# A change to a kernel

A Trainium2 kernel in raw Bass. Each change is traced through the code before it is run; then its result is given, and at the end why.

## The inputs

The reference program's inputs, by name, type and shape:

~~~text
x: float32 [8, 512, 512]
ctx_768: float32 [8, 512, 384]
mask_BxS2_bf1: bool [8, 512]
L0_attn_Wq: float32 [512, 1024]
L0_attn_bq: float32 [1024]
L0_attn_Wk: float32 [512, 1024]
L0_attn_bk: float32 [1024]
L0_attn_Wv: float32 [512, 1024]
L0_attn_bv: float32 [1024]
L0_attn_Wo: float32 [1024, 512]
L0_attn_bo: float32 [512]
L0_xattn_Wq: float32 [512, 512]
L0_xattn_Wk: float32 [384, 512]
L0_xattn_Wv: float32 [384, 512]
L0_xattn_Wo: float32 [512, 512]
L0_ffn_w_gate: float32 [1536, 512]
L0_ffn_w_up: float32 [1536, 512]
L0_ffn_w_down: float32 [512, 1536]
~~~

## The kernel

This version passes the check below. Parts that the changes do not touch are left out, as marked.

~~~python
from contextlib import ExitStack
import concourse.bass as bass
from concourse import mybir
F32 = mybir.dt.float32
F32R = mybir.dt.float32r
I16 = mybir.dt.int16
U16 = mybir.dt.uint16
U8 = mybir.dt.uint8
ALU = mybir.AluOpType
ACT = mybir.ActivationFunctionType
AX_X = mybir.AxisListType.X
AX_XY = mybir.AxisListType.XY
RMAX = bass.bass_isa.ReduceOp.max
P = 128
B, S, D, CD = 8, 512, 512, 384
T = B * S
DK = D // P
CK = CD // P
NT = S // P
NH = 16
HB = B // 2
HD = 64
HP = NH // 2
XD = D // NH
XG = D // P
FF = 1536
FT = FF // P
# ... lines 28 to 32 left out
ONES = 3
# ... lines 34 to 38 left out
    def sb(self, name, shape, dt=F32):
        return self.ctx.enter_context(self.nc.sbuf_tensor(f"{self.tag}_{name}", shape, dt))
    def ps(self, name, shape, dt=F32):
        return self.ctx.enter_context(self.nc.psum_tensor(f"{self.tag}_{name}", shape, dt))
    def sem(self, name):
        self.sems.append(self.nc.alloc_semaphore(f"{self.tag}_{name}"))
        return self.sems[-1]
# ... lines 46 to 48 left out
def f32(ap):
    return ap.bitcast(F32)
def self_attention_stage(nc, env):
    ident, mhalf = env["ident"], env["minus_half"]
    o_raw, wsp, xd, x1d = env["o_raw"], env["w_split"], env["x"], env["x1"]
# ... lines 54 to 56 left out
    N = B * HP
    LAST = N - HP
    DONE = LAST // HP * NT
    U = 8
# ... lines 61 to 66 left out
    with ExitStack() as ctx:
        sp = Space(nc, ctx, "sa")
        w_raw = sp.sb("w_raw", [P, 3, DK, P])
# ... lines 70 to 78 left out
        xh = sp.sb("xh", [P, 2, DK, S], F32R)
        xl = sp.sb("xl", [P, 2, DK, S], F32R)
# ... lines 81 to 91 left out
        ex = sp.sb("ex", [P, U, S])
# ... lines 93 to 96 left out
        osb = sp.sb("osb", [HD, 2, S])
        on = sp.sb("on", [P, 2, S])
# ... lines 99 to 114 left out
        pj = sp.ps("pj", [P, 2, S])
        st = sp.ps("st", [P, 2, S])
        tr = sp.ps("tr", [P, 2, S])
        ov = sp.ps("ov", [P, S])
# ... lines 119 to 121 left out
        zeroed = sp.sem("zeroed")
        w_in = sp.sem("w_in")
        act_w = sp.sem("act_w")
        dve_w = sp.sem("dve_w")
        w_out = sp.sem("w_out")
        w_back = [sp.sem(f"w_back{i}") for i in range(2)]
        wo_in = sp.sem("wo_in")
        act_wo = sp.sem("act_wo")
        dve_wo = sp.sem("dve_wo")
# ... lines 131 to 136 left out
        dve_xl = sp.sem("dve_xl")
# ... lines 138 to 158 left out
        act_ov = sp.sem("act_ov")
# ... lines 160 to 194 left out
        tail_acc = [pj[:, 0], pj[:, 1], ms[:, :], st[:, 0]]
        tail_x = [xb[:, 0], xb[:, 1], x1[:, 0], x1[:, 1]]
        tail_norm = [xm[:, :], xr[:, 0], xr[:, 1], on[:, 0]]
        tail_turn = [tr[:, 0], tr[:, 1], st[:, 1], ov[:, :]]
        tail_xo = [xo[:, 0], xo[:, 1], oh[:, 0:DK], oh[:, DK:2 * DK]]
# ... lines 200 to 205 stand in the diff
        def out_tile(s, late):
            b, i = s // HP - 1, s % HP - 2 - late
            return NT * b + i if 0 <= i < NT and 0 <= b < B - 1 else None
        def keys_at(s):
            return 3 if out_tile(s, 0) is None else 4
        def queries_at(s):
            return 5 if out_tile(s, 0) is None else 6
        def slots(first=-U):
            return ((G, G // U, G % U) for G in range(first, U * N + U))
        @block.sync
        def _(e):
            def load_raw(n):
                if n:
                    e.wait_ge(dve_w, 3 * n)
                for m in range(3):
                    e.dma_start(w_raw[:, m], weights[m][n]).then_inc(w_in, 16)
            def load_out_weights(k):
                if k:
                    e.wait_ge(dve_wo, k)
                e.dma_start(wo_raw[:, :], env["Wo"][k * P:(k + 1) * P, :]).then_inc(wo_in, 16)
            def store_split(n):
                e.wait_ge(act_w, 3 * n + 3)
                e.wait_ge(dve_w, 3 * n + 3)
                e.dma_start(wsp[n], f32(w[:, n % 2])).then_inc(w_out, 16)
            def load_split(n):
                e.wait_ge(pe_v, n - 1)
                e.wait_ge(w_out, 16 * min(HP, n - 1))
                e.dma_start(f32(w[:, n % 2]), wsp[n % HP]).then_inc(w_back[n % 2], 16)
            def load_x(j):
                if j >= 2:
                    e.wait_ge(dve_xn, j - 1)
                e.dma_start(xr[:, j % 2], xd[rows(j)]).then_inc(xr_in[j % 2], 16)
# ... lines 238 to 263 left out
            def store_transposed(j):
                e.wait_ge(act_xo, j + 1)
                e.dma_start(env["xn2_hi"][:, :, rows(j)], f32(xo[:, j % 2])).then_inc(xo_out[j % 2], 16)
                e.wait_ge(dve_xo, j + 1)
                e.dma_start(env["xn2_lo"][:, :, rows(j)], f32(xol[:, j % 2])).then_inc(xo_out[j % 2], 16)
# ... lines 269 to 275 left out
            for i in range(2, NT):
                load_x(i)
            load_raw(1)
# ... lines 279 to 286 stand in the diff
                    load_heads(out_tile(s, -1))
                if t == 2 and out_tile(s, -1) is not None:
                    load_residual(out_tile(s, -1))
                if t == 3 and norm_tile(s, -1) is not None:
                    load_x(norm_tile(s, -1))
# ... lines 292 to 294 left out
                if t == 6 and out_tile(s, 0) is not None:
                    store_residual(out_tile(s, 0))
                if t == 7 and 0 < s <= LAST:
                    store_heads(s - 1)
# ... lines 299 to 310 stand in the diff
                e.dma_start(x1d[at], tail_x[i]).then_inc(tail_out, 16)
                e.wait_ge(act_tt, i + 1)
                e.dma_start(env["xn2_hi"][:, :, at], f32(tail_xo[i])).then_inc(tail_out, 16)
                e.wait_ge(dve_tt, i + 1)
                e.dma_start(env["xn2_lo"][:, :, at], f32(tail_xol[i])).then_inc(tail_out, 16)
            for i in range(2):
                e.wait_ge(on_out[i], 16 * (LAST // 2))
                e.wait_ge(x1_out[i], 16 * (DONE // 2))
                e.wait_ge(xo_out[i], 32 * (DONE // 2))
            e.wait_ge(tail_out, 16 * 3 * NT)
            e.wait_ge(w_out, 16 * HP)
        @block.scalar
        def _(e):
            def split_weights(n, m):
                e.wait_ge(w_in, 48 * n + 48)
                if n >= 2:
                    e.wait_ge(pe_v, n - 1)
                nc.scalar.activation(w[:, n % 2, m, 0], w_raw[:, m], ACT.Copy,
                                     scale=SCALE if m == QM else 1.0).then_inc(act_w, 1)
            def split_out_weights(k):
                e.wait_ge(wo_in, 16 * k + 16)
                nc.scalar.activation(wo_hi[:, k], wo_raw[:, :], ACT.Copy).then_inc(act_wo, 1)
            def transposed_x(j):
                b, i = j // NT, j % NT
                e.wait_ge(pe_xt, j + 1)
                nc.scalar.activation(xh[:, b % 2, :, rows(i)], ms[:, :].rearrange("p (k t) -> p k t", t=P),
                                     ACT.Copy).then_inc(act_xh, 1)
# ... lines 338 to 345 left out
            def value(n):
# ... lines 347 to 349 left out
                nc.scalar.activation(vt[:, :], pj[:, 0], ACT.Copy).then_inc(act_vt, 1)
# ... lines 351 to 395 left out
            nc.scalar.activation(bias[:, 0], b_raw[:, 0], ACT.Copy).then_inc(b_set, 1)
            nc.scalar.activation(bias[:, 1], b_raw[:, 1], ACT.Copy, scale=SCALE).then_inc(b_set, 1)
# ... lines 398 to 404 left out
            for G, s, t in slots():
# ... lines 406 to 413 left out
                if t == 5 and out_tile(s, 1) is not None:
                    transposed_out(out_tile(s, 1))
                if t == 7 and norm_tile(s, 0) is not None:
                    transposed_x(norm_tile(s, 0))
                if 0 <= G - TR < U * N:
# ... lines 419 to 426 stand in the diff
                if t == 4 and out_tile(s, -1) is not None:
                    high_heads(out_tile(s, -1))
                if t == queries_at(s) and s + 1 < N:
# ... lines 430 to 437 stand in the diff
                    tail_heads(HP - 2)
# ... lines 439 to 442 left out
        def _(e):
            def split_weights(n, m):
                e.wait_ge(act_w, 3 * n + m + 1)
                if m == QM:
                    nc.vector.scalar_tensor_tensor(w[:, n % 2, m, 1], w_raw[:, m], SCALE, f32(w[:, n % 2, m, 0]),
                                                   ALU.mult, ALU.subtract).then_inc(dve_w, 1)
                else:
                    nc.vector.tensor_tensor(w[:, n % 2, m, 1], w_raw[:, m], f32(w[:, n % 2, m, 0]),
                                            ALU.subtract).then_inc(dve_w, 1)
            def split_out_weights(k):
                e.wait_ge(act_wo, k + 1)
                nc.vector.tensor_tensor(wo_lo[:, k], wo_raw[:, :], f32(wo_hi[:, k]), ALU.subtract).then_inc(dve_wo, 1)
# ... lines 455 to 572 left out
            for G, s, t in slots():
# ... lines 574 to 592 left out
                if t == 7 and s + 1 < N and out_tile(s, 0) is None:
                    low_query(s + 1, 1)
                if t == 0 and 0 <= s < N and out_tile(s - 1, 0) is not None:
                    low_query(s, 1)
                if 0 <= G - TR < U * N:
# ... lines 598 to 605 stand in the diff
                    out_normalised(out_tile(s, 1))
                if t == 3 and norm_tile(s, 0) is not None:
                    normalised(norm_tile(s, 0))
                if t == 4 and out_tile(s, 0) is not None:
# ... lines 610 to 617 stand in the diff
            for i in range(NT + 2):
# ... lines 619 to 627 left out
        def _(e):
# ... lines 629 to 638 left out
            def low_heads(j):
                e.wait_ge(act_oh, j + 1)
                nc.gpsimd.tensor_tensor(ol[:, :, :], o[:, :, :], f32(oh[:, :, :]), ALU.subtract).then_inc(pool_ol, 1)
# ... lines 642 to 679 left out
        def _(e):
# ... lines 681 to 702 left out
            def projection(n, m, bank):
                b = n // HP
                passes = [(part, xx) for part, xx in ((0, xh), (1, xh), (0, xl))]
                for i, (part, xx) in enumerate(passes):
                    for k in range(DK):
                        yield nc.tensor.matmul(pj[:, bank], w[:, n % 2, m, part, k], xx[:, b % 2, k],
                                               start=(i == 0 and k == 0), stop=(i == 2 and k == DK - 1))
# ... lines 710 to 749 left out
            def turn(v):
                first, kt = v - v % NT, v % NT
# ... lines 752 to 853 left out
def output_stage(nc, env, name):
    ident, mhalf = env["ident"], env["minus_half"]
    final = name == "c"
    KT = CTX_TILES if final else HP
# ... lines 858 to 866 left out
    RING = 4
    LW = 2
# ... lines 869 to 872 left out
    with ExitStack() as ctx:
        sp = Space(nc, ctx, f"{name}p")
        w_raw = sp.sb("w_raw", [P, 2, LW, D])
        w_hi = sp.sb("w_hi", [P, KT, D], F32R)
        w_lo = sp.sb("w_lo", [P, KT, D], F32R)
# ... lines 878 to 909 left out
        w_in = [sp.sem(f"w_in{i}") for i in range(2)]
        act_w = sp.sem("act_w")
        dve_w = sp.sem("dve_w")
# ... lines 913 to 929 left out
        dve_xl = sp.sem("dve_xl")
# ... lines 931 to 937 left out
        def load_o(e, n):
            c, k, g = n % RING, n % KT, n // KT
            at = slice(g * S, (g + 1) * S)
# ... lines 941 to 1011 left out
        def _(e):
# ... lines 1013 to 1027 left out
            def store_transposed(g):
                at = slice(g * S, (g + 1) * S)
# ... lines 1030 to 1058 left out
        def _(e):
# ... lines 1060 to 1092 left out
            def low_or_maximum(j):
                g, t = j // NT, j % NT
                cols = slice(t * P, (t + 1) * P)
# ... lines 1096 to 1142 left out
        def _(e):
# ... lines 1144 to 1149 left out
            def product(i):
                g, t = i // NT, i % NT
                cols = slice(t * P, (t + 1) * P)
# ... lines 1153 to 1186 left out
def mask_stage(nc, env):
    with ExitStack() as ctx:
        sp = Space(nc, ctx, "mk")
# ... lines 1190 to 1204 left out
        def _(e):
# ... lines 1206 to 1208 left out
            nc.vector.tensor_scalar(mask_n[:, :], mask_f[:, :], 1.0, BIG, ALU.subtract, ALU.mult).then_inc(mask_done, 1)
def cross_attention_stage(nc, env):
    ident, ident_r = env["ident"], env["ident_r"]
    c_raw, c_sums = env["c_raw"], env["c_sums"]
    SCALE = XD ** -0.5
    HS = 4
    U = HS * NT
    N = B * XG
    LM, LA, AV = 2, 8, 3
    EX, EL, RING = 4, 3, 3
    VW = 2 * XD + 2
    MR = 3 * XD
# ... lines 1221 to 1233 stand in the diff
        xq = sp.sb("xq", [P, 2, DK, S], F32R)
        xc = sp.sb("xc", [P, 2, CK, S], F32R)
# ... lines 1236 to 1241 left out
        q4 = sp.sb("q4", [P, RING, HS, S], F32R)
        k4 = sp.sb("k4", [P, RING, HS, S], F32R)
        vc = sp.sb("vc", [P, 2, NT, NH, VW], F32R)
        ex = sp.sb("ex", [P, EX, S])
        eh = sp.sb("eh", [P, EL, S], F32R)
# ... lines 1247 to 1264 stand in the diff
        dve_cl = sp.sem("dve_cl")
# ... lines 1266 to 1283 left out
        high_done = {x: sp.sem(f"{x}_eh") for x in ("act", "dve", "pool")}
# ... lines 1285 to 1291 stand in the diff
        def columns(tile, n):
            if CK <= n < 2 * CK:
                return tile
            return tile.rearrange("p (g j d) -> p g d j", j=HS, d=XD)
        def split_columns(tile, n):
            if CK <= n < 2 * CK:
                return tile
            return tile.rearrange("p (g d j) -> p g d j", j=HS, d=XD)
# ... lines 1300 to 1313 left out
        @block.sync
# ... lines 1315 to 1334 stand in the diff
                e.dma_start(maskb[:, :], env["mask_f"][b:b + 1, :].partition_broadcast(P)).then_inc(maskb_in, 16)
            def stack(n, tile, src, part):
                e.dma_start(f32(tile[part * XD:(part + 1) * XD, n % RING]), f32(src[:, :])
                            ).then_inc(stacked[n % RING], 16)
            def stack_keys(n):
# ... lines 1340 to 1342 left out
                e.dma_start(f32(k4[MR:MR + 1, r]), env["mask_n"][n // XG:n // XG + 1, :].partition_broadcast(HS)).then_inc(stacked[r], 16)
# ... lines 1344 to 1358 left out
            def outputs(n, j):
# ... lines 1360 to 1388 stand in the diff
                    stack_keys(n)
                    stack_queries(n)
# ... lines 1391 to 1403 stand in the diff
                e.wait_ge(pe_ct, j + 1)
                nc.scalar.activation(xc[:, 0, :, cols(j % NT)], ms[:, 0:CD].rearrange("p (k t) -> p k t", t=P),
                                     ACT.Copy).then_inc(act_ch, 1)
            def high_key(n):
# ... lines 1408 to 1410 left out
                nc.scalar.activation(kh[:, :], km[:, :], ACT.Copy).then_inc(act_kh, 1)
            def high_query(n):
                e.wait_ge(pe_q, n + 1)
                nc.scalar.activation(qh[:, :], pj[:, 1], ACT.Copy).then_inc(act_qh, 1)
            def high_value(j):
                b, kt = j // NT, j % NT
                e.wait_ge(pe_v, j + 1)
                nc.scalar.activation(vc[:, b % 2, kt, :, 0:XD], ms[:, :].rearrange("p (h d) -> p h d", d=XD),
                                     ACT.Copy).then_inc(act_vh, 1)
            def max_row(n):
# ... lines 1421 to 1423 left out
                nc.scalar.activation(mrow[:, :], ms[0:HS, :], ACT.Copy).then_inc(act_mr, 1)
            def exponent(a):
# ... lines 1426 to 1433 stand in the diff
                    return
                e.wait_ge(act_ex, a + 1)
                if a >= EL:
                    e.wait_ge(pe_av, a - EL + 1)
# ... lines 1438 to 1451 stand in the diff
                if j is not None:
# ... lines 1453 to 1473 left out
        def _(e):
            def low_context(j):
                e.wait_ge(act_ch, j + 1)
                at = (slice(None), slice(None), cols(j % NT))
                nc.vector.tensor_tensor(xc[:, 1][at], ms[:, 0:CD].rearrange("p (k t) -> p k t", t=P),
                                        f32(xc[:, 0][at]), ALU.subtract).then_inc(dve_cl, 1)
# ... lines 1480 to 1485 left out
            def low_query(n):
# ... lines 1487 to 1489 left out
                nc.vector.tensor_tensor(ql[:, :], pj[:, 1], f32(qh[:, :]), ALU.subtract).then_inc(dve_ql, 1)
            def low_value(j):
                b, kt = j // NT, j % NT
                e.wait_ge(act_vh, j + 1)
                nc.vector.tensor_tensor(vc[:, b % 2, kt, :, XD:2 * XD], ms[:, :].rearrange("p (h d) -> p h d", d=XD),
                                        f32(vc[:, b % 2, kt, :, 0:XD]), ALU.subtract).then_inc(dve_vl, 1)
# ... lines 1496 to 1500 left out
            def high_exponent(a):
# ... lines 1502 to 1506 left out
                nc.vector.tensor_copy(eh[:, a % EL], ex[:, a % EX]).then_inc(high_done["dve"], 1)
            def low_exponent(a):
                if LOW[a % 8] != "dve":
                    return
                wait_high(e, a)
# ... lines 1512 to 1523 stand in the diff
                if 0 <= m < U * N:
                    maximum(m)
                if t == 11 and value_tile(s, 0) is not None:
                    low_value(value_tile(s, 0))
                if t == 0 and value_tile(s - 1, 1) is not None:
# ... lines 1529 to 1541 left out
        def _(e):
            def low_key(n):
# ... lines 1544 to 1546 left out
                nc.gpsimd.tensor_tensor(kl[:, :], km[:, :], f32(kh[:, :]), ALU.subtract).then_inc(pool_kl, 1)
# ... lines 1548 to 1555 left out
            def low_exponent(a):
# ... lines 1557 to 1559 left out
                nc.gpsimd.tensor_tensor(el[:, a % EL], ex[:, a % EX], f32(eh[:, a % EL]),
# ... lines 1561 to 1567 stand in the diff
                if 0 <= a - 1 < U * N:
# ... lines 1569 to 1574 left out
        def _(e):
# ... lines 1576 to 1583 left out
            def transpose_context(j):
                bank_free()
                e.wait_ge(cr_in[j % NT], 16 * (j // NT) + 16)
                if j % NT == 0 and j:
                    e.wait_ge(pe_k, XG * (j // NT))
                    e.wait_ge(pe_v, j)
                for k in range(CK):
# ... lines 1591 to 1624 stand in the diff
                        yield nc.tensor.matmul(ms[:, :], xc[:, part, k, cols(kt)], w[:, CK + k],
                                               start=(i == 0 and k == 0), stop=(i == 2 and k == CK - 1))
# ... lines 1627 to 1651 left out
            def product(a):
# ... lines 1653 to 1655 left out
                if kt == 0:
                    e.wait_ge(dve_vl, NT * b + NT)
                    if a:
                        e.wait_ge(act_ov, a // NT)
                values = vc[:, b % 2, kt, HS * g + h]
                nc.tensor.matmul(ov[0:VW, :], values, eh[:, a % EL], start=(kt == 0), stop=False)
# ... lines 1662 to 1667 stand in the diff
                if 0 <= G - LA < U * N:
# ... lines 1669 to 1701 left out
        self.columns = columns
# ... lines 1703 to 1756 left out
def gate_up_stage(nc, env):
# ... lines 1758 to 1762 left out
    PIECES = T // W2
    BANKS = 4
    ROUNDS = 2 * FT
    AHEAD = 3
    with ExitStack() as ctx:
        sp = Space(nc, ctx, "gu")
        xh = sp.sb("xh", [P, DK, T], F32R)
        xl = sp.sb("xl", [P, DK, T], F32R)
        qi = sp.sb("qi", [P, 2, DK, S], I16)
        w_raw = sp.sb("w_raw", [P, 2, D])
        wd = sp.sb("wd", [P, 2, D])
        w_hi = sp.sb("w_hi", [P, 2, DK, P], F32R)
        w_lo = sp.sb("w_lo", [P, 2, DK, P], F32R)
        ev = sp.sb("ev", [P, 2, HALF])
        g_buf = sp.sb("g", [P, PIECES, W2])
        gq = sp.sb("gq", [P, 2, W2], I16)
# ... lines 1779 to 1792 stand in the diff
        act_wh = sp.sem("act_wh")
# ... lines 1794 to 1796 left out
        dve_mx = sp.sem("dve_mx")
# ... lines 1798 to 1803 stand in the diff
        dve_gs = sp.sem("dve_gs")
        dve_sm = sp.sem("dve_sm")
        g_out = [sp.sem(f"g_out{i}") for i in range(PIECES)]
        deq = Dequant(nc, sp, D, dve_q)
# ... lines 1808 to 1815 stand in the diff
        def _(e):
            def load_weights(r):
                if r >= 2:
                    e.wait_ge(dve_q, deq.STEPS * (r - 1))
                e.dma_start(w_raw[:, r % 2], weights[r // FT][r % FT]).then_inc(w_in[r % 2], 16)
# ... lines 1821 to 1828 stand in the diff
                e.wait_ge(dve_sm, PIECES * j + n + 1)
                e.dma_start(gate_at(j, n), g_buf[:, n]).then_inc(g_out[n], 16)
# ... lines 1831 to 1836 left out
            for b in range(B):
                e.dma_start(f32(xh[tokens(b)]), env["xn3"][tokens(b)]).then_inc(x_in[b], 16)
# ... lines 1839 to 1850 left out
            for h in range(2):
                e.wait_ge(out[h], 16 * ROUNDS)
# ... lines 1853 to 1855 left out
        def _(e):
# ... lines 1857 to 1861 left out
            def product(r, b):
                if B * r + b >= BANKS:
                    e.wait_ge(act_ev, B * r + b - BANKS + 1)
# ... lines 1865 to 1874 stand in the diff
                last.then_inc(pe_acc, 1)
            transposes(0)
            for r in range(ROUNDS):
# ... lines 1878 to 1884 stand in the diff
        def _(e):
            def high_weights(r):
                e.wait_ge(pe_tr, r + 1)
                nc.scalar.activation(w_hi[:, r % 2], pt[:, r % 2], ACT.Copy).then_inc(act_wh, 1)
# ... lines 1889 to 1898 stand in the diff
                    e.wait_ge(out[h], 16 * r)
                    e.wait_ge(dve_mx, 2 * (r - 1) + h + 1)
                e.wait_ge(pe_acc, B * r + b + 1)
                nc.scalar.activation(ev[:, h, c * S:(c + 1) * S], acc[:, b % BANKS], ACT.Copy,
# ... lines 1903 to 1913 left out
            for r in range(ROUNDS):
                if r == FT:
                    g_scale.wait(e)
                for b in range(B):
# ... lines 1918 to 1933 stand in the diff
            def weights_tile(r):
                e.wait_ge(w_in[r % 2], 16 * (r // 2) + 16)
                if r >= 2:
                    e.wait_ge(pe_tr, r - 1)
                deq.tile(e, w_raw[:, r % 2], wd[:, r % 2], r % 2, deq.STEPS * r)
            def low_weights(r):
                e.wait_ge(act_wh, r + 1)
# ... lines 1941 to 1950 stand in the diff
                e.wait_ge(act_xh, b + 1)
                nc.vector.tensor_tensor(xl[tokens(b)], qi[:, b % 2], f32(xh[tokens(b)]), ALU.subtract).then_inc(dve_xl, 1)
            def quantise_gate(j, n):
                e.wait_ge(g_in[n], 16 * j + 16)
                nc.vector.tensor_scalar(gq[:, n % 2], g_buf[:, n], gsc.inverse[:, 0:1], None,
# ... lines 1956 to 1966 left out
            def maxima(r, h):
                sc = usc if r >= FT else gsc
                at = 2 * (r % FT) + h
                e.wait_ge(act_ev, B * r + HB * (h + 1))
                nc.vector.tensor_reduce(sc.partial[:, at:at + 1], ev[:, h], AX_X, ALU.max,
# ... lines 1972 to 1992 stand in the diff
# ... lines 1993 to 1996 left out
                if j >= 0:
# ... lines 1998 to 2008 stand in the diff
                    silu(j, 3)
                maxima(r, 1)
def multiply_down_stage(nc, env):
    ssc, usc, osc = env["silu_scale"], env["up_scale"], env["prod_scale"]
    W = 2 * S
    PIECES = T // W
# ... lines 2015 to 2019 left out
    RING, QR, DR = 4, 4, 4
# ... lines 2021 to 2024 left out
    with ExitStack() as ctx:
        sp = Space(nc, ctx, "md")
        w_hi = sp.sb("w_hi", [P, FT, D], F32R)
        w_lo = sp.sb("w_lo", [P, FT, D], F32R)
# ... lines 2029 to 2036 left out
        w_raw = sp.sb("w_raw", [P, 2, FF])
# ... lines 2038 to 2051 left out
        w_in = [sp.sem(f"w_in{i}") for i in range(2)]
# ... lines 2053 to 2069 left out
        def columns(j, q):
            return (slice(None), slice(4 * q, 4 * q + 4), slice(j * P, (j + 1) * P))
        @block.sync
        def _(e):
            def load(m):
                j, at = m // PIECES, slice(m % PIECES * W, (m % PIECES + 1) * W)
# ... lines 2076 to 2079 left out
            def load_weights(j):
                if j >= 2:
                    e.wait_ge(dve_q, deq.STEPS * (j - 1))
                e.dma_start(w_raw[:, j % 2], w[j]).then_inc(w_in[j % 2], 16)
            def load_chunk(i):
                g, k = i // FT, i % FT
                at = slice(g * S, (g + 1) * S)
# ... lines 2087 to 2156 left out
        def _(e):
            def low_weights(j, q):
                e.wait_ge(act_wh, QUADS * j + q + 1)
                nc.vector.tensor_tensor(w_lo[columns(j, q)], turned[:, q].rearrange("p (k o) -> p k o", o=P),
                                        f32(w_hi[columns(j, q)]), ALU.subtract).then_inc(dve_wl, 1)
# ... lines 2162 to 2218 left out
        def _(e):
# ... lines 2220 to 2229 left out
            def product(i):
# ... lines 2231 to 2234 left out
                for t in range(NT):
                    cols = slice(t * P, (t + 1) * P)
# ... lines 2237 to 2247 left out
    sp = Space(nc, ctx, "top")
    env["ident"] = ident = sp.sb("ident", [P, P])
    env["ident_r"] = ident_r = sp.sb("ident_r", [P, P], F32R)
    env["minus_half"] = mhalf = sp.sb("minus_half", [P, 8])
    for name, columns in (("x", T // P), ("gate", 2 * FT), ("up", 2 * FT), ("silu", 4 * FT), ("prod", 4 * FT)):
# ... lines 2253 to 2276 left out
    env = dict(zip(_ENV, args))
# ... lines 2278 to 2286 left out
        env[name] = nc.dram_tensor(name, shape, F32, kind="Internal").ap()
# ... lines 2288 to 2312 left out
~~~

## The check

Each version is built for the chip and then run in the instruction-level simulator with its race detector on. The run must end, and the outputs must be finite and agree with the reference within bounds. A version can fail by a data race, a semaphore race, a deadlock, NaN or inf, wrong values, a read of memory that it has not written, or a refusal by the build. The simulator fills memory that was never written with NaN and refuses most reads of bytes that still belong to an earlier tile.

## Change 1, to the kernel above

~~~diff
--- before.py
+++ after.py
@@ -200,6 +200,9 @@
         tail_xol = [xol[:, 0], xol[:, 1], ol[:, 0:DK], ol[:, DK:2 * DK]]
         block = ctx.enter_context(nc.Block())
         rows = lambda j: slice(j * P, (j + 1) * P)
+        def out_weights(s, t):
+            k = 2 * (s - 6) + t // 4
+            return k if t % 4 == 2 and 0 <= k < HP else None
         def norm_tile(s, late):
             b, i = s // HP + 1, s % HP - 2 - late
             return NT * b + i if 0 <= i < NT and 0 < b < B else None
@@ -279,8 +282,12 @@
             for G, s, t in slots():
                 if t == 0 and HP <= s + 2 < N:
                     load_split(s + 2)
-                if t == 0 and 0 <= s < HP:
-                    load_out_weights(s)
+                if t == 0 and 0 < s and s + 2 < HP:
+                    load_raw(s + 2)
+                if t == 1 and 0 < s and s + 1 < HP:
+                    store_split(s + 1)
+                if t % 4 == 3 and out_weights(s, t - 1) is not None:
+                    load_out_weights(out_weights(s, t - 1))
                 if t == 0 and out_tile(s, 2) is not None:
                     store_transposed(out_tile(s, 2))
                 if t == 1 and out_tile(s, -1) is not None:
@@ -299,12 +306,9 @@
                 if t == 4 and s == N - 2:
                     load_residuals()
                 if t == 7 and s == -1:
+                    load_raw(2)
                     store_split(0)
                     store_split(1)
-                if t == 7 and 0 <= s and s + 2 < HP:
-                    store_split(s + 2)
-                if t == 7 and s + 3 < HP:
-                    load_raw(s + 3)
             for i in range(NT):
                 at = rows(NT * (B - 1) + i)
                 e.wait_ge(dve_tx, i + 1)
@@ -419,8 +423,8 @@
                     high_exponent(G - TR)
                 if 0 <= G < U * N:
                     exponent(G)
-                if t in (1, 3, 5) and 0 <= s and s + 2 < HP:
-                    split_weights(s + 2, t // 2)
+                if t in (3, 5, 7) and 0 <= s and s + 2 < HP:
+                    split_weights(s + 2, t // 2 - 1)
                 if t == keys_at(s) and s + 1 < N:
                     high_key(s + 1, 0)
                     high_key(s + 1, 1)
@@ -430,8 +434,8 @@
                     high_query(s + 1, 0)
                 if t == queries_at(s) + 1 and s + 1 < N:
                     high_query(s + 1, 1)
-                if t == 7 and 0 <= s < HP:
-                    split_out_weights(s)
+                if t % 4 == 0 and out_weights(s - (t == 0), (t - 2) % 8) is not None:
+                    split_out_weights(out_weights(s - (t == 0), (t - 2) % 8))
                 if s == N - 1 and t < HP - 2:
                     tail_heads(t)
                 if s == N - 1 and t == 7:
@@ -598,8 +602,8 @@
                     low_exponent(G - TR)
                 if t == 0 and norm_tile(s, 0) is not None:
                     statistics(norm_tile(s, 0))
-                if t in (1, 3, 5) and 0 <= s and s + 2 < HP:
-                    split_weights(s + 2, t // 2)
+                if t in (3, 5, 7) and 0 <= s and s + 2 < HP:
+                    split_weights(s + 2, t // 2 - 1)
                 if t == 1 and norm_tile(s, 0) is not None:
                     aggregate(norm_tile(s, 0))
                 if t == 3 and out_tile(s, 1) is not None:
@@ -610,8 +614,8 @@
                     out_statistics(out_tile(s, 0))
                 if t == 6 and out_tile(s, 0) is not None:
                     out_aggregate(out_tile(s, 0))
-                if t == 7 and 0 <= s < HP:
-                    split_out_weights(s)
+                if t % 4 == 0 and out_weights(s - (t == 0), (t - 2) % 8) is not None:
+                    split_out_weights(out_weights(s - (t == 0), (t - 2) % 8))
             e.wait_ge(act_th, HP)
             nc.vector.tensor_tensor(tail_low[HP - 1], tail_raw[HP - 1], f32(tail_high[HP - 1]),
                                     ALU.subtract).then_inc(dve_tl, 1)
@@ -1221,13 +1225,13 @@
     STACKS = 16 * 7
     KPASS, QPASS = (3, 3, 3), (0, 0, 0, 3, 3, 3, 3)
     VPASS = ((0, 0, 0, 0, 0, 0, 0, 3, 2, 2, 2), (0, 0, 0, 0, 0, 0, 0, 0, 0, 0, 0, 0, 3, 2, 2, 2))
-    ORDER = (0, 1, 2, 6, 7, 8, 9, 3, 4, 5)
     HIGH = ("act", "pool", "act", "dve", "act", "pool", "act", "act")
     LOW = ("pool", "dve", "pool", "dve", "pool", "dve", "pool", "dve")
     def nth(table, engine, a):
         return sum(1 for i in range(a + 1) if table[i % len(table)] == engine)
     with ExitStack() as ctx:
         sp = Space(nc, ctx, "ca")
+        w_raw = sp.sb("w_raw", [P, 2, D])
         w_hi = sp.sb("w_hi", [P, 10, D], F32R)
         w_lo = sp.sb("w_lo", [P, 10, D], F32R)
         cr = sp.sb("cr", [P, NT, CD])
@@ -1247,18 +1251,18 @@
         el = sp.sb("el", [P, EL, S], F32R)
         negm = sp.sb("negm", [P, 2, NT, HS], F32R)
         mrow = sp.sb("mrow", [HS, S], F32R)
-        osb = sp.sb("osb", [VW, HS, S])
+        osb = sp.sb("osb", [VW, 2, S])
         pj = sp.ps("pj", [P, 2, S])
         st = sp.ps("st", [P, 2, S])
         mx = sp.ps("mx", [P, 2, S])
         ov = sp.ps("ov", [P, S])
         ms = sp.ps("ms", [P, S])
-        w_in = [sp.sem(f"w_in{i}") for i in range(EX)]
+        w_in = [sp.sem(f"w_in{i}") for i in range(2)]
         act_w = sp.sem("act_w")
         dve_w = sp.sem("dve_w")
         ones_set = sp.sem("ones_set")
         cr_in = [sp.sem(f"cr_in{i}") for i in range(NT)]
-        xq_in = [sp.sem(f"xq_in{i}") for i in range(2)]
+        xq_in = sp.sem("xq_in")
         maskb_in = sp.sem("maskb_in")
         pe_ct = sp.sem("pe_ct")
         act_ch = sp.sem("act_ch")
@@ -1285,7 +1289,7 @@
         low_done = {x: sp.sem(f"{x}_el") for x in ("dve", "pool")}
         pe_av = sp.sem("pe_av")
         act_ov = sp.sem("act_ov")
-        o_out = [sp.sem(f"o_out{i}") for i in range(HS)]
+        o_out = [sp.sem(f"o_out{i}") for i in range(2)]
         block = ctx.enter_context(nc.Block())
         cols = lambda i: slice(i * P, (i + 1) * P)
         xs = env["ctx"].rearrange("(n p) d -> n p d", p=P)
@@ -1315,20 +1319,20 @@
         def _(e):
             tiles = [(env[n].rearrange("(k p) n -> k p n", p=P), k)
                      for n, kk in (("Wk2", CK), ("Wv2", CK), ("Wq2", DK)) for k in range(kk)]
-            def load_weights(i):
-                w, k = tiles[ORDER[i]]
-                if i >= EX:
-                    e.wait_ge(dve_w, i - EX + 1)
-                e.dma_start(ex[:, i % EX], w[k]).then_inc(w_in[i % EX], 16)
+            def load_weights(n):
+                w, k = tiles[n]
+                if n >= 2:
+                    e.wait_ge(dve_w, n - 1)
+                e.dma_start(w_raw[:, n % 2], w[k]).then_inc(w_in[n % 2], 16)
             def load_context(j):
                 if j >= NT:
                     e.wait_ge(pe_ct, j - NT + 1)
                 e.dma_start(cr[:, j % NT], xs[j]).then_inc(cr_in[j % NT], 16)
-            def load_x(b, part):
+            def load_x(b):
                 if b:
                     e.wait_ge(pe_q, XG * b)
-                e.dma_start(f32(xq[:, part]), env["xn2_lo" if part else "xn2_hi"][:, :, b * S:(b + 1) * S]
-                            ).then_inc(xq_in[part], 16)
+                for part, name in enumerate(("xn2_hi", "xn2_lo")):
+                    e.dma_start(f32(xq[:, part]), env[name][:, :, b * S:(b + 1) * S]).then_inc(xq_in, 16)
             def load_mask(b):
                 if b:
                     e.wait_ge(dve_km, XG * b)
@@ -1360,29 +1364,25 @@
                 b, g = n // XG, n % XG
                 at = slice(b * S, (b + 1) * S)
                 e.wait_ge(act_ov, HS * n + j + 1)
-                e.dma_start(c_raw[g, :, j * XD:(j + 1) * XD, at], osb[0:2 * XD, j]).then_inc(o_out[j], 16)
-                e.dma_start(c_sums[HS * g + j:HS * g + j + 1, at], osb[2 * XD:2 * XD + 1, j]
-                            ).then_inc(o_out[j], 16)
+                e.dma_start(c_raw[g, :, j * XD:(j + 1) * XD, at], osb[0:2 * XD, j % 2]).then_inc(o_out[j % 2], 16)
+                e.dma_start(c_sums[HS * g + j:HS * g + j + 1, at], osb[2 * XD:2 * XD + 1, j % 2]
+                            ).then_inc(o_out[j % 2], 16)
             load_context(0)
             load_weights(0)
             load_weights(1)
-            load_context(1)
-            load_weights(2)
-            for i in range(2, NT):
+            for i in range(1, NT):
                 load_context(i)
             load_mask(0)
-            load_weights(3)
-            load_x(0, 0)
-            for i in range(4, 7):
-                load_weights(i)
-            load_x(0, 1)
-            for i in range(7, 10):
-                load_weights(i)
+            for n in range(2, 6):
+                load_weights(n)
+            load_x(0)
+            for n in range(6, 10):
+                load_weights(n)
             e.wait_ge(ones_set, ONES)
             for G, s, t in slots():
                 n = s + 2
-                if t == 7 and s >= 0 and s % XG == 1 and s // XG + 1 < B:
-                    load_x(s // XG + 1, 0)
+                if t % NT == 0 and 0 < s:
+                    outputs(s - 1, t // NT)
                 if t == 5 and 0 <= s < N:
                     max_rows(s)
                 if t == 8 and n < N:
@@ -1391,13 +1391,11 @@
                 if t == 1 and s >= 0 and s % XG == 0 and s // XG + 1 < B:
                     for i in range(NT):
                         load_context(NT * (s // XG + 1) + i)
-                if t % NT == 1 and 0 < s:
-                    outputs(s - 1, t // NT)
                 if t == 9 and s >= 0 and s % XG == 1 and s // XG + 1 < B:
                     load_mask(s // XG + 1)
-                    load_x(s // XG + 1, 1)
-            for j in range(HS):
-                e.wait_ge(o_out[j], 32 * N)
+                    load_x(s // XG + 1)
+            for i in range(2):
+                e.wait_ge(o_out[i], 32 * 2 * N)
         @block.scalar
         def _(e):
             def high_context(j):
@@ -1426,8 +1424,6 @@
                 e.wait_ge(pe_st, a + 1)
                 if a >= EX:
                     wait_low(e, a - EX)
-                elif a == 0:
-                    e.wait_ge(dve_w, len(ORDER))
                 nc.scalar.activation(ex[:, a % EX], st[:, a % 2], ACT.Exp, scale=SCALE).then_inc(act_ex, 1)
             def high_exponent(a):
                 if HIGH[a % 8] != "act":
@@ -1438,14 +1434,15 @@
                 nc.scalar.activation(eh[:, a % EL], ex[:, a % EX], ACT.Copy).then_inc(high_done["act"], 1)
             def out_rows(n, j):
                 e.wait_ge(pe_av, U * n + NT * j + NT)
-                if n:
-                    e.wait_ge(o_out[j], 32 * n)
-                nc.scalar.activation(osb[:, j], ov[0:VW, :], ACT.Copy).then_inc(act_ov, 1)
-            for i, n in enumerate(ORDER):
-                if i < NT:
-                    high_context(i)
-                e.wait_ge(w_in[i % EX], 16 * (i // EX) + 16)
-                nc.scalar.activation(split_columns(w_hi[:, n], n), columns(ex[:, i % EX], n), ACT.Copy).then_inc(act_w, 1)
+                k = HS * n + j
+                if k >= 2:
+                    e.wait_ge(o_out[j % 2], 32 * (k // 2))
+                nc.scalar.activation(osb[:, j % 2], ov[0:VW, :], ACT.Copy).then_inc(act_ov, 1)
+            for n in range(10):
+                e.wait_ge(w_in[n % 2], 16 * (n // 2) + 16)
+                nc.scalar.activation(split_columns(w_hi[:, n], n), columns(w_raw[:, n % 2], n), ACT.Copy).then_inc(act_w, 1)
+                if 1 <= n <= NT:
+                    high_context(n - 1)
             for G, s, t in slots():
                 n = s + 2
                 j = emptied(t)
@@ -1512,12 +1509,12 @@
                 nc.vector.tensor_tensor(el[:, a % EL], ex[:, a % EX], f32(eh[:, a % EL]),
                                         ALU.subtract).then_inc(low_done["dve"], 1)
             nc.vector.memset(f32(vc[:, :, :, :, 2 * XD:VW]), 1.0).then_inc(ones_set, 1)
-            for i, n in enumerate(ORDER):
-                if i < NT:
-                    low_context(i)
-                e.wait_ge(act_w, i + 1)
-                nc.vector.tensor_tensor(split_columns(w_lo[:, n], n), columns(ex[:, i % EX], n),
+            for n in range(10):
+                e.wait_ge(act_w, n + 1)
+                nc.vector.tensor_tensor(split_columns(w_lo[:, n], n), columns(w_raw[:, n % 2], n),
                                         f32(split_columns(w_hi[:, n], n)), ALU.subtract).then_inc(dve_w, 1)
+                if 1 <= n <= NT:
+                    low_context(n - 1)
             for G, s, t in slots():
                 n = s + 2
                 m = G + U - LM
@@ -1561,7 +1558,6 @@
                                         ALU.subtract).then_inc(low_done["pool"], 1)
             nc.gpsimd.memset(f32(q4[MR:MR + 2]), 1.0).then_inc(ones_set, 1)
             nc.gpsimd.memset(f32(k4[MR:MR + 2]), 1.0).then_inc(ones_set, 1)
-            e.wait_ge(ones_set, ONES)
             for G, s, t in slots():
                 n = s + 2
                 a = G - LA
@@ -1591,34 +1587,26 @@
                     last = nc.tensor.transpose(ms[:, cols(k)], cr[:, j % NT, cols(k)], ident[:, :])
                 last.then_inc(pe_ct, 1)
                 issued["context"] += 1
+            def projection(first, tiles, xx, g, bank):
+                for i, (w, part) in enumerate(((w_hi, 0), (w_lo, 0), (w_hi, 1))):
+                    for k in range(tiles):
+                        yield nc.tensor.matmul(pj[:, bank], w[:, first + k, cols(g)], xx[:, part, k],
+                                               start=(i == 0 and k == 0), stop=(i == 2 and k == tiles - 1))
             def key_projection(n):
                 if n % XG == 0:
                     e.wait_ge(act_ch, NT * (n // XG) + NT)
                     e.wait_ge(dve_cl, NT * (n // XG) + NT)
-                if n == 0:
-                    e.wait_ge(dve_w, CK)
                 if n:
                     e.wait_ge(dve_km, n)
-                for i, (w, part) in enumerate(((w_hi, 0), (w_lo, 0), (w_hi, 1))):
-                    for k in range(CK):
-                        yield nc.tensor.matmul(pj[:, 0], w[:, k, cols(n % XG)], xc[:, part, k],
-                                               start=(i == 0 and k == 0), stop=(i == 2 and k == CK - 1))
+                return projection(0, CK, xc, n % XG, 0)
             def query_projection(n):
-                b, g = n // XG, n % XG
-                if n == 0:
-                    e.wait_ge(dve_w, CK + DK)
+                if n % XG == 0:
+                    e.wait_ge(xq_in, 32 * (n // XG) + 32)
                 if n:
                     e.wait_ge(dve_ql, n)
-                for i, (w, part) in enumerate(((w_hi, 0), (w_lo, 0), (w_hi, 1))):
-                    if g == 0 and i != 1:
-                        e.wait_ge(xq_in[part], 16 * b + 16)
-                    for k in range(DK):
-                        yield nc.tensor.matmul(pj[:, 1], w[:, 2 * CK + k, cols(g)], xq[:, part, k],
-                                               start=(i == 0 and k == 0), stop=(i == 2 and k == DK - 1))
+                return projection(2 * CK, DK, xq, n % XG, 1)
             def value_projection(j):
                 bank_free()
-                if j == 0:
-                    e.wait_ge(dve_w, len(ORDER))
                 kt = j % NT
                 for i, (part, w) in enumerate(((0, w_hi), (0, w_lo), (1, w_hi))):
                     for k in range(CK):
@@ -1662,6 +1650,9 @@
                 nc.tensor.matmul(ov[0:VW, :], values, el[:, a % EL], start=False, stop=(kt == NT - 1)).then_inc(pe_av, 1)
             for j in range(NT):
                 transpose_context(j)
+            e.wait_ge(ones_set, ONES)
+            e.wait_ge(act_w, 10)
+            e.wait_ge(dve_w, 10)
             work = {}
             for G, s, t in slots():
                 n = s + 2
@@ -1779,14 +1770,13 @@
         sg = sp.sb("sg", [P, W2])
         sq = sp.sb("sq", [P, W2], U16)
         c1 = sp.sb("c1", [P, 1])
+        first = sp.sb("first", [P, 1])
         acc = sp.ps("acc", [P, BANKS, S])
         pt = sp.ps("pt", [P, 2, DK, P])
         x_in = [sp.sem(f"x_in{b}") for b in range(B)]
         dve_xq = sp.sem("dve_xq")
         act_xh = sp.sem("act_xh")
-        act_xf = sp.sem("act_xf")
         dve_xl = sp.sem("dve_xl")
-        pool_xl = sp.sem("pool_xl")
         w_in = [sp.sem(f"w_in{i}") for i in range(2)]
         dve_q = sp.sem("dve_q")
         pe_tr = sp.sem("pe_tr")
@@ -1798,6 +1788,7 @@
         out = [sp.sem(f"out{i}") for i in range(2)]
         g_in = [sp.sem(f"g_in{i}") for i in range(PIECES)]
         c_done = sp.sem("c_done")
+        c_first = sp.sem("c_first")
         dve_gq = sp.sem("dve_gq")
         act_sg = sp.sem("act_sg")
         dve_sq = sp.sem("dve_sq")
@@ -1808,8 +1799,6 @@
         x_scale, g_scale = ScaleSteps(nc, sp, xsc), ScaleSteps(nc, sp, gsc)
         block = ctx.enter_context(nc.Block())
         tokens = lambda b: (slice(None), slice(None), slice(b * S, (b + 1) * S))
-        def widened(b):
-            return g_buf[:, 2 * (b // 2 % 2):2 * (b // 2 % 2) + 2].rearrange("p n (k t) -> p (n k) t", t=S)
         def gate_at(j, n):
             return env["gate"][j, :, n * W2:(n + 1) * W2]
         @block.sync
@@ -1821,8 +1810,6 @@
             def load_gate(j, n):
                 if j:
                     e.wait_ge(g_out[n], 16 * j)
-                else:
-                    e.wait_ge(pool_xl, B // 2)
                 e.wait_ge(out[n // 2], 16 * (j + 1))
                 e.dma_start(g_buf[:, n], gate_at(j, n)).then_inc(g_in[n], 16)
             def store_silu(j, n):
@@ -1865,10 +1852,8 @@
                 for n, (ww, xx) in enumerate(((w_hi, xh), (w_lo, xh), (w_hi, xl))):
                     if r == 0 and n == 0:
                         e.wait_ge(act_xh, b + 1)
-                    if r == 0 and n == 2 and b % 2:
-                        e.wait_ge(pool_xl, b // 2 + 1)
-                    if r == 0 and n == 2 and b % 2 == 0:
-                        e.wait_ge(dve_xl, b // 2 + 1)
+                    if r == 0 and n == 2:
+                        e.wait_ge(dve_xl, b + 1)
                     for k in range(DK):
                         last = nc.tensor.matmul(acc[:, b % BANKS], ww[:, r % 2, k], xx[:, k, b * S:(b + 1) * S],
                                                 start=(n == 0 and k == 0), stop=(n == 2 and k == DK - 1))
@@ -1878,7 +1863,7 @@
                 e.wait_ge(dve_wl, r + 1)
                 e.wait_ge(act_wh, r + 1)
                 for b in range(B):
-                    if b == 5 and r + 1 < ROUNDS:
+                    if b == (5 if r == 0 else 1) and r + 1 < ROUNDS:
                         transposes(r + 1)
                     product(r, b)
         @block.scalar
@@ -1889,10 +1874,6 @@
             def high_input(b):
                 e.wait_ge(dve_xq, b + 1)
                 nc.scalar.activation(xh[tokens(b)], qi[:, b % 2], ACT.Copy).then_inc(act_xh, 1)
-                if b % 2:
-                    if b >= 5:
-                        e.wait_ge(pool_xl, b // 2 - 1)
-                    nc.scalar.activation(widened(b), qi[:, b % 2], ACT.Copy).then_inc(act_xf, 1)
             def evict(r, b):
                 h, c = b // HB, b % HB
                 if c == 0 and r:
@@ -1918,16 +1899,15 @@
                     if r == 0 and b + AHEAD < B:
                         high_input(b + AHEAD)
                     evict(r, b)
-                    if b == 5 and r + 1 < ROUNDS:
+                    if b == (5 if r == 0 else 1) and r + 1 < ROUNDS:
                         high_weights(r + 1)
                     if r >= FT and b % 2:
                         sigmoid(r - FT, b // 2)
         @block.gpsimd
         def _(e):
+            nc.gpsimd.partition_all_reduce(first[:, :], env["minus_half"][:, 0:1], P, RMAX).then_inc(c_first, 1)
+            e.wait_ge(c_first, 1)
             x_scale.across(e)
-            for b in range(1, B, 2):
-                e.wait_ge(act_xf, b // 2 + 1)
-                nc.gpsimd.tensor_tensor(xl[tokens(b)], widened(b), f32(xh[tokens(b)]), ALU.subtract).then_inc(pool_xl, 1)
             g_scale.across(e)
         @block.vector
         def _(e):
@@ -1941,10 +1921,8 @@
                 nc.vector.tensor_tensor(w_lo[:, r % 2], pt[:, r % 2], f32(w_hi[:, r % 2]), ALU.subtract).then_inc(dve_wl, 1)
             def quantise_input(b):
                 e.wait_ge(x_in[b], 16)
-                if b >= 2 and b % 2:
-                    e.wait_ge(act_xf, b // 2)
-                elif b >= 2:
-                    e.wait_ge(dve_xl, b // 2)
+                if b >= 2:
+                    e.wait_ge(dve_xl, b - 1)
                 nc.vector.tensor_scalar(qi[:, b % 2], f32(xh[tokens(b)]), xsc.inverse[:, 0:1], None,
                                         ALU.mult).then_inc(dve_xq, 1)
             def low_input(b):
@@ -1972,21 +1950,17 @@
                                         apply_absolute_value=True).then_inc(dve_mx, 1)
             x_scale.row()
             weights_tile(0)
-            low_weights(0)
+            weights_tile(1)
             x_scale.finish(e)
             x_scale.wait(e)
             quantise_input(0)
-            quantise_input(1)
-            low_input(0)
-            weights_tile(1)
-            for b in range(2, B):
-                quantise_input(b)
-                if b % 2 == 0:
-                    low_input(b)
+            low_weights(0)
+            for b in range(1, B + 1):
+                if b < B:
+                    quantise_input(b)
+                low_input(b - 1)
             for r in range(ROUNDS):
                 j = r - FT
-                if 0 < r and r + 1 < ROUNDS:
-                    weights_tile(r + 1)
                 if r == FT:
                     e.wait_ge(dve_mx, 2 * FT)
                     g_scale.row()
@@ -1998,11 +1972,14 @@
                     quantise_gate(j, 0)
                     quantise_gate(j, 1)
                     silu(j, 0)
+                if r + 1 < ROUNDS:
+                    low_weights(r + 1)
+                if r + 2 < ROUNDS:
+                    weights_tile(r + 2)
+                if j >= 0:
                     quantise_gate(j, 2)
                     silu(j, 1)
                 maxima(r, 0)
-                if r + 1 < ROUNDS:
-                    low_weights(r + 1)
                 if j >= 0:
                     quantise_gate(j, 3)
                     silu(j, 2)
~~~

### Trace

1. Hunks in diff order.
- Self-attention: adds `out_weights(s, t)`. Sync moves `load_raw`, `store_split` and `load_out_weights` (`w_raw`, `w`, `wsp`, `wo_raw`; `w_in`, `w_out`, `wo_in`). At s=-1, t=7, `load_raw(2)` now precedes both stores.
- ACT and DVE: `split_weights(s+2, ..)` moves from t 1,3,5 to t 3,5,7. `split_out_weights` moves to slots 6 to 10.
- Cross-attention: drops `ORDER`, adds `w_raw [P,2,D]`, halves `osb`, uses two `w_in`, one `xq_in` and two `o_out`. Load order and prologues change, a Pool wait goes, the PE waits for all weights up front, and it gets a shared `projection`.
- Gate/up: adds `first` and `c_first`, and removes `act_xf`, `pool_xl` and `widened`. All `xl` goes to DVE, transposes move to b=1, and weight tiles run one further ahead.

2. `out_weights` counts. For k=0, s=6: load at t=3, split at t=4. For k=1: load at t=7, split at s=7, t=0, where (0-2)%8=6 gives 2·0+1=1. For k=7: load at s=9, t=7, split at s=10, t=0. Each load waits `dve_wo >= k`, so single `wo_raw` is free. The first `out_tile(s,0)` is s=10. The PE consumer's wait is left out.

3. `load_raw` counts. Loads 0 and 1 come before the loop, load 2 at s=-1, and loads 3 to 7 at s=1 to 5, t=0. `load_raw(3)` waits `dve_w >= 9`, which `split_weights(2, 2)` provides at s=0, t=7. ACT's split of 3 begins at s=1, t=3 with `w_in >= 192`, so it reads landed bytes. No cycle arises.

4. `w_out` counts. Stores 0 and 1 are at s=-1, and stores 2 to 7 at s=1 to 6, t=1. `load_split(8)` at s=6, t=0 waits 16·min(8,7)=112. Exactly stores 0 to 6 have been issued, giving 112, so slot 0 (store 6) is safe to refill. `load_split(9)` at s=7 waits 128, after store 7. This is closed.

5. Who keeps a split from overwriting `w` while a store reads it? `split_weights(n)` on ACT waits `w_in >= 48*n+48` and `pe_v >= n-1`; DVE waits `act_w`. Neither waits `w_out`. A link to `store_split(n-2)` is the load on the same sync queue: a later DMA's completion shows that an earlier one on the same engine and ring has finished reading, as the Trainium skill's DMA page states (per SDMA engine).
- Old code, n=2: `store_split(0)`, `store_split(1)`, then `load_raw(2)`. `w_in >= 144` came from a DMA behind the store.
- New code, n=4: store 2 at s=1, t=1; `load_raw(4)` at s=2, t=0; split at s=2, t=3. The link remains. For n=3, store 1 is at s=-1 and `load_raw(3)` at s=1, so it remains too. For n=7, store 5 is at s=4, t=1 and load 7 at s=5, t=0.
- New code, n=2: `load_raw(2)` is issued before `store_split(0)`. ACT at s=0, t=3 writes `w[:, 0, 0, 0]` after `w_in >= 144` and `pe_v >= 1`. Neither follows from the store.

6. Could another DMA supply that link before s=0, t=3? Sync at s=0 prints `load_split` only from s=6, `load_out_weights` now only from s=6, `load_heads` only for `out_tile` (s>=9), `load_x` from s=1, and `store_heads` from s=1. The old `load_out_weights(0)` at s=0 is gone as well. `pe_v >= 1` says the PE has read `w`, not that the store DMA has. The store of slot 0 (128 partitions of 12 KiB) thus races the writes of ACT, and of DVE to the low half. Some handlers in ACT's loop are left out, but no printed wait closes it.

7. Cross-attention weights. `load_weights(n)` waits `dve_w >= n-1`: for n=2 that is 1, so tile 0 is split and slot 0 free; for n=9 it is 8, tile 7. Tiles 0 to 2 are Wk, 3 to 5 Wv and 6 to 9 Wq, matching `first` = 0 and 2·CK = 6. ACT and DVE both place context j after tile j+1, with no crossed order. `w_raw` adds 4 KiB and `osb` gives up 4 KiB.

8. `osb` with two slots. Row k=4n+j waits `o_out[j%2] >= 32*(k//2)`. For k=2 that is 32, `outputs(0,0)`, issued at s=1, t=0. For k=3 it is 32 on slot 1, from `outputs(0,1)` at t=4. At the end each slot has 2N uses of 32, equal to `32 * 2 * N`. `load_x(b)` waits `pe_q >= 4b` and `xq_in` reaches 32(b+1). Removing Pool's `ones_set` wait leaves the stacking covered, since sync still waits before it. `key_projection` now waits at the call; its call lines are left out.

9. Gate/up prologue. The old DVE order had `low_weights(0)` before any `quantise_input`, so ACT must issue `high_weights(0)` before `high_input(0)`. Moving `low_weights(0)` after `quantise_input(0)` therefore cannot lock. `quantise_input(b)` waits `dve_xl >= b-1`, meaning `low_input(b-2)` is done, which itself waited `act_xh`; `qi` slot b%2 is free.

10. Gate/up rounds. r=0: DVE `low_weights(1)` waits `act_wh >= 2`; ACT gives it at b=5, needing PE transposes(1), whose tile was made in the prologue. r=1: transposes(2) at b=1 need tile 2, made in DVE's round 0. ACT's `evict(1,0)` needs `dve_mx >= 1`, also round 0. High weights of r+1 follow `pe_tr`, behind the products of r-1 in PE order, so `w_hi` is free. In round 12, `silu(0,0)` needs the sigmoid at b=1, whose prior high weights need tile 13 from round 11. The sync loop is left out. `first` is a written [P,1] output and reads `minus_half`, whose fill is left out.

11. Weighing. Most counts close, and no cycle is found. The remaining fault is step 5: `store_split(0)` reading `w[:, 0]` against `split_weights(2, 0)`, left unordered by placing `load_raw(2)` ahead of the stores. The forecast is a data race. The doubt is whether the detector credits DMA queue order, and what the omitted handlers wait for.

Verdict before the run: it fails with a data race (chance of passing: 42 in 100).

### Result

The version failed with a data race.

~~~text
RaceCondition: Single-core race (core 0)
WRITE(sa_w) without proper synchronization with prior op READ(sa_w) that updates sa_w_out to 16, but this WRITE only waited on sa_w_out >= 0. The prior op is SDMA packets on HWDGE queue of SP (qSPDynamicHW) engines 0,1,2,3,4,5,6,7,8,9,10,11,12,13,14,15 (#22 on engine 0).
Prior Instruction I-145 :  SP DMACopy wait:S[sa_dve_w]>=3 out=[dt.float32@w_split_set:[[3072, 128], [1, 3072]]] in=[dt.float32@sa_w_set:[[6144, 128], [1, 3072]]] queue=qSPDynamicHW mode=Copy oob_is_err=True cce_op=AluOpType.bypass single_packet=False ant_dge_precooked=True  update:S[sa_w_out]+=16
Current Instruction I-1210 : ACT Activation wait:S[sa_pe_v]>=1 out=[dt.float32r@sa_w_set:[[6144, 128], [1, 512]]] in=[dt.float32@sa_w_raw_set:[[1536, 128], [1, 512]], 0, 1, 0] func=ActivationFunctionType.Copy  update:S[sa_act_w]++1
~~~

## Trying a fix

Step 5 found it: I-145 is `store_split(0)` reading `w` (wait `dve_w` >= 3), and I-1210 is ACT's `split_weights(2, 0)` (wait `pe_v` >= 1). The repair puts `load_raw(2)` behind the stores. An ACT wait on `w_out` >= 16 could mix counts from both stores.

~~~diff
--- before.py
+++ after.py
@@ -307,7 +307,7 @@
                     load_residuals()
                 if t == 7 and s == -1:
-                    load_raw(2)
                     store_split(0)
                     store_split(1)
+                    load_raw(2)
             for i in range(NT):
                 at = rows(NT * (B - 1) + i)
~~~

With `load_raw(2)` queued behind both stores, `w_in` >= 144 again implies that `store_split(0)` has read `w`. The move adds no cycle: `load_raw(2)` waits `dve_w` >= 6, which `store_split(1)` already waits for. Loads 3 to 7 already follow the store of the slot they guard. The remaining risk is a second fault in the later stages, whose gate/up sync loop and cross-attention call lines are left out. The printed counts there close, so a pass is likely. Chance of passing: 85 in 100.

The patched version passed the check.

The run confirms that issuing `load_raw(2)` behind both stores removes the reported race and uncovers no second fault; the patched version was not run on a chip. It cures the fault by restoring the old order of these three calls. It gives up the early place that the change gave `load_raw(2)` and keeps the rest. No hunk was tested alone.

## Why change 1 failed

The deciding rule is the one on the Trainium skill's DMA page: within one queue of one DMA engine, a later transfer's completion shows that an earlier one has finished reading. Before the change, the place of `load_raw(2)` behind `store_split(0)`, with both spread over the same 16 engines, protected slot 0. On a chip the store could write partly overwritten weights to `wsp`, which `load_split(8)` later reloads; whether timing would show it is not run.

The trace in hindsight. The forecast of a data race was right, by the right cause. Step 5 decided it, by finding that n = 2 alone loses the protection of queue position; step 6 ruled out another printed DMA in between. The results settle step 11's doubt about queue order: the order with the load in front is refused and the order with the load behind passes, which fits a detector that credits an earlier read on the same queue. The failing run also shows that no omitted handler closed the gap. Step 9 inferred ACT's left-out prologue from the old DVE order, and step 10 left the sync loop open. The failing run stopped at the race, so it does not confirm steps 7 to 10; the patched version leaves the code they cover unchanged and passed, which bears out their conclusions.

To carry over. When a DMA is moved ahead of another DMA on the same queue, check whether a wait on the moved DMA's semaphore was the only thing showing that the other had finished reading a buffer about to be overwritten. On a sync or scalar queue, such a wait shows this only for the DMA engines that both of them use.
